# A change to a kernel

A Trainium2 kernel in raw Bass. Each change is traced through the code before it is run; then its result is given, and at the end why.

## The inputs

The reference program's inputs, by name, type and shape:

~~~text
x: float32 [100000, 64]
src: int32 [50000]
dst: int32 [50000]
edge_attr_32: float32 [50000, 32]
L1_gnn_W1n: float32 [64, 128]
L1_gnn_b1n: float32 [128]
L1_gnn_W2n: float32 [128, 64]
L1_gnn_b2n: float32 [64]
L1_gnn_W1e: float32 [32, 64]
L1_gnn_b1e: float32 [64]
L1_gnn_W2e: float32 [64, 64]
L1_gnn_b2e: float32 [64]
L1_gnn_res_w: float32 [1]
L1_gnn_dp_scale: float32 [1]
L1_gnn_gamma: float32 [64]
L1_gnn_beta: float32 [64]
~~~

## The kernel

This version passes the check below. Parts that the changes do not touch are left out, as marked.

~~~python
from contextlib import ExitStack
import concourse.bass as bass
from concourse import mybir
F32 = mybir.dt.float32
F16 = mybir.dt.float16
I32 = mybir.dt.int32
ALU = mybir.AluOpType
ACT = mybir.ActivationFunctionType
AX_X = mybir.AxisListType.X
P = 128
C = 64
CE = 32
N = 100000
E0 = 50000
T = 392
E = T * P
NC = 784
NP = NC * P
PADKEY = NP - 1
G = 7
NG = T // G
GC = G * C
NLO = 256
NHI = NP // NLO
ZROW = E
TROWS = E + P
SKIP = float(1 << 20)
# ... lines 28 to 31 left out
DCH = 28
NDC = NC // DCH
RW = 4
DW = RW + C
GR = 4
NGR = T // GR
TG = 14
NTR = NGR // TG
# ... lines 40 to 46 left out
    def next(self):
        self.n += 1
        self.previous = len(self.names)
        self.names = {}
    def sem(self, name):
        if name not in self.names:
            pool, k = self.sets[self.n % 2], len(self.names)
            if k == len(pool):
                pool.append(self.ctx.enter_context(self.nc.semaphore(f"phase{self.n % 2}_{k}")))
            self.names[name] = pool[k]
        return self.names[name]
    def landed(self, name, total):
        if name not in self.kept:
            self.kept[name] = Landed(self.ctx.enter_context(self.nc.semaphore(name)))
        return self.kept[name].next(total)
    def clear_previous(self, sp):
        for s in self.sets[1 - self.n % 2][:self.previous]:
            sp.sem_clear(s)
class Landed:
    def __init__(self, sem):
        self.sem, self.at, self.end = sem, 0, 0
    def next(self, total):
        self.at, self.end = self.end, self.end + total
        return self
def wait_apart(eng, passed, *waits):
    for sem, value in waits:
        eng.wait_ge(sem, value)
    eng.sem_inc(passed, 1)
class Chain:
    def __init__(self, eng, sem, base=0):
        self.eng, self.sem, self.base, self.n = eng, sem, base, 0
    def do(self, ins):
        ins.then_inc(self.sem, 1)
        self.n += 1
    def wait(self):
        self.eng.wait_ge(self.sem, self.base + self.n)
def turns(eng, n, body, last_apart=False):
    body(0)
    with eng.Fori(1, n - last_apart) as i:
        body(i)
    if last_apart:
        body(n - 1)
def later(i):
    return not isinstance(i, int) or i > 0
def reused(i, b, n):
    return later(i) or b >= n
def bcast(ap, n):
    return ap.unsqueeze(2).to_broadcast([ap.shape[0], ap.shape[1], n])
def program(nc, x, src, dst, attr_t, w1n, b1n, w2n, b2n, w1e, b1e, w2e, b2e, res_w, dp_scale, gamma, beta, out):
    with ExitStack() as ctx:
        def sb(name, shape, dt=F32):
            return ctx.enter_context(nc.sbuf_tensor(name, shape, dt))
        def psum(name, shape):
            return ctx.enter_context(nc.psum_tensor(name, shape, F32))
        def dram(name, shape):
            return nc.dram_tensor(name, shape, F32).ap()
        ph = Phase(nc, ctx)
        lowrow = [nc.dram_tensor(f"lowrow{a}", [E], F16).ap() for a in range(2)]
        node_tab = dram("node_tab", [NP, 4])
        s_rec = dram("s_rec", [E, DW])
        xn = dram("xn", [E, C])
        fe_nat = dram("fe_nat", [E, C])
        d_rec = dram("d_rec", [E, DW])
# ... lines 110 to 117 stand in the diff
        ones = sb("ones", [P, P])
        strict16 = sb("strict16", [P, P], F16)
# ... lines 120 to 126 stand in the diff
        beta_b = sb("beta_b", [P, C])
        key = sb("key", [P, 2, T])
        rank = sb("rank", [P, 2, T])
        skey_col = sb("skey_col", [P, 2, T])
        rdeg = sb("rdeg", [P, 2, T])
        TS = T + 2 * G
# ... lines 133 to 136 left out
        end_idx = sb("end_idx", [P, 2, TS], I32)
        scat_idx = sb("scat_idx", [P, 2, TS], I32)
        acc = sb("acc", [P, T, C])
# ... lines 140 to 166 left out
        cursor = [0]
# ... lines 168 to 182 left out
        class Norm:
# ... lines 184 to 207 left out
            def root(self, act, k):
                act.wait_ge(self.s_var, k + 1)
                nc.scalar.activation(self.r, self.r, ACT.Sqrt).then_inc(self.s_root, 1)
            def shift(self, dve, k):
                dve.wait_ge(self.s_root, k + 1)
                nc.vector.scalar_tensor_tensor(self.b, self.m, -0.5, self.r, ALU.mult, ALU.mult
                                               ).then_inc(self.s_shift, 1)
            def apply(self, act, rows, to, func, k, cols=None):
                cols = range(self.n) if cols is None else cols
# ... lines 217 to 224 left out
            def done(self, eng, k):
                eng.wait_ge(self.s_out, k + 1)
        def keys():
            ph.next()
            s_in, s_conv, s_low, s_turn, s_col, s_row, s_iota = (
                ph.sem(n) for n in ("k_in", "k_conv", "k_low", "k_turn", "k_col", "k_row", "k_iota"))
            s_zero, s_clear, s_const, s_par = (ph.sem(n) for n in ("k_zero", "k_clear", "k_const", "k_par"))
# ... lines 232 to 239 left out
            with nc.Block() as block:
                @block.sync
                def _(sp):
                    ph.clear_previous(sp)
                    for a, arr in enumerate((src, dst)):
                        sp.dma_start(raw[:, a, :].rearrange("p (b e) -> p b e", b=NTB),
                                     arr.rearrange("(b p e) -> p b e", b=NTB, p=TB)).then_inc(s_in, 16)
                    sp.dma_start(res_col[:], res_w.unsqueeze(0).to_broadcast([P, 1])).then_inc(s_par, 16)
                    sp.dma_start(dp_col[:], dp_scale.unsqueeze(0).to_broadcast([P, 1])).then_inc(s_par, 16)
# ... lines 249 to 268 stand in the diff
                    pool.wait_ge(s_const, 4)
                    for m, op, fill in ((ident, ALU.not_equal, 1.0), (strict, ALU.is_gt, 0.0)):
                        nc.gpsimd.affine_select(out=m[:], in_=m[:], compare_op=op, fill=fill, base=0,
                                                pattern=[[1, P]], channel_multiplier=-1).then_inc(s_const, 1)
# ... lines 273 to 279 stand in the diff
                    nc.vector.tensor_scalar(low, raw, NLO - 1, None, ALU.bitwise_and).then_inc(s_low, 1)
                    nc.vector.tensor_copy(rowf, raw).then_inc(s_conv, 1)
                    dve.wait_ge(s_low, 1)
# ... lines 283 to 305 left out
                def _(pe):
                    pe.wait_ge(s_conv, 3)
                    pe.wait_ge(s_const, 6)
                    for a in range(2):
                        for j, rows in enumerate((rowf, rowl)):
                            for b in range(NTB):
                                nc.tensor.transpose(bank[2 * a + j][:, b * TB:(b + 1) * TB],
                                                    rows[:, a, b * P:(b + 1) * P], ident[0:TB, 0:TB]
# ... lines 314 to 321 stand in the diff
            tab = take(NC, 4)
            XR = 4
            xr = [take(G, C) for _ in range(XR)]
            s_xin = [ph.landed(f"t_xin{b}", 16 * G * (XT // G // XR)).sem for b in range(XR)]
            s_xst = [ph.sem(f"t_xst{b}") for b in range(XR)]
            xview = xn.rearrange("(g k p) d -> g p k d", k=G, p=P)
            def turn_of(body):
                def turn(i):
                    for b in range(2):
                        for a in range(2):
                            body(i, b, a, i * 4 + b * 2 + a)
                return turn
            with nc.Block() as block:
# ... lines 335 to 344 left out
                def _(pool):
                    for g in range(XT // G):
# ... lines 347 to 349 left out
                        for k in range(G):
                            t = g * G + k
                            nc.gpsimd.indirect_dma_start(
                                xr[b][:, k, :], None, x,
# ... lines 354 to 365 stand in the diff
                    def hot(i, b, a, n):
                        if reused(i, b, 1):
                            dve.wait_ge(s_used, n - 1)
# ... lines 369 to 374 left out
                        ins.then_inc(s_hot, 1)
# ... lines 376 to 398 left out
                    for a in range(2):
                        for k, ps in ((0, bank[a]), (1, bank[6 + a])):
                            cols = slice(k * NHI, (k + 1) * NHI)
# ... lines 402 to 428 left out
        def ranks():
# ... lines 430 to 441 left out
            b1, b2 = take(1), take(C)
            at = [take(GR * P, parts=2 * CE) for _ in range(2)]
            zb, hid = take(GR * P), take(GR * P)
            fe = [take(GR, 2, C) for _ in range(2)]
            s_rec_in = [take(G, DW) for _ in range(G)]
            pos, lastp, any_ = take(T), take(T), take(T)
            s_build, s_big, s_rest, s_sum, s_x, s_pick, s_own = (
                [ph.sem(f"r_{n}{a}") for a in range(2)] for n in ("build", "big", "rest", "sum", "x", "pick", "own"))
            s_row = [[ph.sem(f"r_row{a}{b}") for b in range(2)] for a in range(2)]
            s_clear, s_w, s_z, s_zb, s_hid, s_mm, s_ft = (
                ph.sem("e_" + n) for n in ("clear", "w", "z", "zb", "hid", "mm", "ft"))
            s_at, s_fst = ([ph.sem(f"e_{n}{b}") for b in range(2)] for n in ("at", "fst"))
# ... lines 454 to 460 stand in the diff
            def each(a, i, body):
                for b in range(TG):
                    body(a, i, b, i * TG + b)
            def loops(eng, a, body, last_apart=False):
                turns(eng, NTR, lambda i: each(a, i, body), last_apart)
            with nc.Block() as block:
                @block.sync
                def _(sp):
                    ph.clear_previous(sp)
                    sp.wait_ge(s_clear, 2)
# ... lines 471 to 475 left out
                    def load(a, i, b, g):
                        if reused(i, b, 2):
                            sp.wait_ge(s_build[a], g - 1)
                        elif a:
                            sp.wait_ge(s_build[0], NGR)
                        sp.dma_start(rows16[b % 2], lowrow[a].unsqueeze(0)[:, bass.ds(g * (GR * P), GR * P)]
                                     .to_broadcast([P, GR * P])).then_inc(s_row[a][b % 2], 16)
# ... lines 483 to 530 left out
                def _(act):
# ... lines 532 to 548 left out
                    def record(i, b):
# ... lines 550 to 553 left out
                        act.dma_start(s_rec_in[r][:, :, RW:DW], xview[s]).then_inc(s_xr[r], 16)
# ... lines 555 to 561 left out
                    with act.Fori(1, FROM) as i:
                        each(1, i, split)
                    act.wait_ge(s_ready, 1)
                    act.wait_ge(s_xst, 16)
# ... lines 566 to 571 stand in the diff
                        pe.wait_ge(s_build[a], g + 1)
                        later_group = reused(i, b, 1)
# ... lines 574 to 621 left out
                def _(dve):
                    def own(a, i, b, g):
# ... lines 624 to 629 stand in the diff
                        t = bass.ds(g * GR + k, 1)
                        nc.vector.tensor_scalar(low_hot[b % 2][:, k, :], steps16[:, 0:NLO], low_col[:, a, t], None, ALU.is_equal)
                        nc.vector.tensor_scalar(high_hot[b % 2][:, k, :], steps16[:], high_col[:, a, t], None, ALU.is_equal)
                        nc.vector.tensor_scalar(same[b % 2][k], rows16[b % 2][:, k * P:GR * P], low_col[:, a, t], None, ALU.is_equal
                                                ).then_inc(s_own[a], 1)
                    def close(a, i, b, g):
# ... lines 636 to 638 left out
                        dve.wait_ge(s_own[a], g * GR + GR)
# ... lines 640 to 642 left out
                    def remain(a, i, b, g):
                        dve.wait_ge(s_big[a], g + 1)
                        for h in range(2):
                            ins = nc.vector.tensor_tensor(rest[(b + 1) % 2][:, h, :], bank[2 * a + h][:, 0:NHI],
                                                          big[(b + 1) % 2][:, h, :], ALU.subtract)
                        ins.then_inc(s_rest[a], 1)
                    def pick(a, i, b, g, k):
                        n = g * GR + k
                        dve.wait_ge(s_x[a], n + 1)
                        nc.vector.scalar_tensor_tensor(junk[k], bank[4 + k][:, 0:NHI], 1.0, high_hot[b % 2][:, k, :], ALU.mult, ALU.mult,
                                                       accum_out=rank[:, a, bass.ds(n, 1)]).then_inc(s_pick[a], 1)
# ... lines 654 to 667 stand in the diff
                        if isinstance(i, int):
                            return (i * TG + b + 1) // TG, (b + 1) % TG, g + 1
                        return (i, b + 1, g + 1) if b < TG - 1 else (i + 1, 0, g + 1)
# ... lines 671 to 689 left out
                    def assemble(a, rec, put):
                        c = asm
                        base, deg = looked[:, a, :, 2 * a], looked[:, a, :, 2 * a + 1]
# ... lines 693 to 743 left out
        class Sums:
# ... lines 745 to 756 left out
            def load(self, sp, i, b, g):
                if reused(i, b, 2):
                    sp.wait_ge(*self.summed(g - 1))
                elif b == 0:
                    sp.wait_ge(self.s_zero, 2)
                sp.dma_start(self.join_row[b % 2], joins[self.a].unsqueeze(0)[:, bass.ds(g * (G * P), G * P)]
                             ).then_inc(self.s_join[b % 2], 16)
# ... lines 764 to 789 left out
            def summed(self, n):
                return self.s_in, n * G
# ... lines 792 to 797 left out
        NB = 4
        TURN = 8
        NT = NG // TURN
        DH = DCH // 2
        assert NT * TURN == NG and NDC == 4 * NT and DH == 2 * G
        class Order:
# ... lines 804 to 811 left out
            def fetch(self, act):
                act.dma_start(self.meta, self.rec[:, 0:RW].rearrange("(t p) f -> p t f", p=P)).then_inc(self.s_in, 16)
            def fields(self, dve):
# ... lines 815 to 817 left out
                dve.wait_ge(self.s_in, 16)
                above = rdeg[:, a, :]
                c.do(nc.vector.tensor_scalar(above, m[:, :, 0], SKIP, None, ALU.is_ge))
                c.wait()
                c.do(nc.vector.scalar_tensor_tensor(skey_col[:, a, :], above, -SKIP, m[:, :, 0], ALU.mult, ALU.add))
# ... lines 823 to 829 stand in the diff
                    c.do(nc.vector.tensor_copy(src_idx[:, 0:T], m[:, :, 2]))
                    c.do(nc.vector.memset(src_idx[:, T:TS], 0))
                    c.do(nc.vector.memset(dst_idx[:, T:TS], 0))
                    c.do(nc.vector.tensor_copy(dst_idx[:, 0:T], skey_col[:, 1, :]))
                c.wait()
            def spot(self, b):
                return bank[b // 2][0:TB, 256 + b % 2 * P:256 + (b % 2 + 1) * P]
            def turn(self, pe):
                pe.wait_ge(self.s_dve, 2)
                for b in range(NTB):
                    nc.tensor.transpose(self.spot(b), skey_col[:, self.a, b * TB:(b + 1) * TB], ident[:]
                                        ).then_inc(self.s_turn, 1)
                pe.wait_ge(self.s_rows, NTB)
# ... lines 843 to 866 left out
            def landed(self, eng):
                eng.wait_ge(self.s_put, 32)
        def first_hop():
            ph.next()
            RD, NB = G, 4
            s_kr = [ph.sem(f"h_kr{b}") for b in range(2)]
            s_rec_in = [ph.sem(f"h_rec{b}") for b in range(NB)]
            s_st = [ph.sem(f"h_st{b}") for b in range(2)]
            s_dve, s_sel, s_tab, s_acc = (ph.sem(n) for n in ("h_dve", "h_sel", "h_tab", "h_acc"))
# ... lines 876 to 878 left out
            rec = [take(G, DW) for _ in range(NB)]
# ... lines 880 to 882 left out
            tb = [take(G, C) for _ in range(2)]
            sums = Sums("h", 0, [(2 * b, 2 * b + 1) for b in range(NB)])
            ln = Norm("h", G)
# ... lines 886 to 888 left out
            sview = s_rec.rearrange("(g k p) f -> g p k f", k=G, p=P)
# ... lines 890 to 894 left out
            with nc.Block() as block:
                @block.sync
                def _(sp):
                    ph.clear_previous(sp)
                    def d_record(g):
                        r, u = g % RD, g // RD
                        if u:
# ... lines 902 to 919 stand in the diff
                def _(pool):
                    for g in range(NG):
                        r, u = g % RD, g // RD
# ... lines 923 to 928 left out
                    for p in put_d:
                        pool.wait_ge(p.sem, p.end)
                @block.scalar
                def _(act):
# ... lines 933 to 936 left out
                    def group(i, b, g):
                        for k in range(G):
                            sums.hand_on(act, i, b, g, k)
                            if g + 1 < NG:
                                if k == 0:
                                    ln.root(act, g + 1)
                                rows = got[(b + 1) % NB]
# ... lines 944 to 966 left out
                def _(dve):
# ... lines 968 to 971 left out
                    def post(g):
                        b2 = g % 2
# ... lines 974 to 980 left out
                    def statistics(g):
                        dve.wait_ge(s_rec_in[g % NB], g // NB * 16 + 16)
# ... lines 983 to 985 left out
                    for g in range(NG):
                        dve.wait_ge(s_kr[g % 2], g // 2 * 16 + 16)
                        if g >= 2:
                            dve.wait_ge(*sums.summed(g - 1))
                        select(0, g, kr[g % 2], sel[g % 2], s_sel)
                        if g + 1 < NG:
                            statistics(g + 1)
                        if g:
# ... lines 994 to 1007 stand in the diff
            got = [take(G, C) for _ in range(NB)]
# ... lines 1009 to 1022 stand in the diff
                        body(i, b, i * TURN + b)
                turns(eng, NT, turn)
            def turn_of(body):
                def turn(i):
                    for b in range(TURN):
                        body(i, b, i * TURN + b)
# ... lines 1029 to 1058 left out
            def uses(i, b, n):
                return i * (TURN // n) + b // n
            with nc.Block() as block:
# ... lines 1062 to 1072 stand in the diff
                                sp.wait_ge(s_nfree[f], i)
                            sp.dma_start(cur[f], v1[f][i + dense * NT]).then_inc(s_nin[f], 16)
                        if dense is not None and 2 <= b < 4 and later(i):
                            sp.wait_ge(s_ndone[f], i)
                            sp.dma_start(vo[f][i + (dense * NT - 1)], res[f]).then_inc(s_nout[f], 16)
                    groups(sp, load)
                    if dense is not None:
                        for f in range(2):
                            sp.wait_ge(s_ndone[f], NT)
                            sp.dma_start(vo[f][dense * NT + NT - 1], res[f]).then_inc(s_nout[f], 16)
                        for f in range(2):
                            sp.wait_ge(s_nout[f], 16 * NT)
                @block.scalar
                def _(act):
                    if to_table is not None:
                        view = to_table[0:E, :].rearrange("(g k p) d -> g p k d", k=G, p=P)
                    def store(i, b, g):
                        if to_table is not None:
                            act.wait_ge(s_tab, g * 2)
                            act.dma_start(view[g - 1], tb[(b - 1) % 2]).then_inc(s_st[(b - 1) % 2], 16)
                    def apply_stage(i, b, rows):
# ... lines 1094 to 1102 stand in the diff
                                nln[b % 2].root(act, i * 4 + b // 2)
                            if k == 3 and reused(i, b, 1):
                                store(i, b, g)
                    if order is not None:
                        act_turns(act, turn_of(group))
                    else:
                        groups(act, group)
                    sums.hand_on(act, NT, 0, NG, 0)
# ... lines 1111 to 1129 stand in the diff
                            wait_apart(pool, passed, sums.summed(g - (NB - 1)))
                        for k in range(G):
                            t = g * G + k
                            nc.gpsimd.indirect_dma_start(
# ... lines 1134 to 1146 stand in the diff
                        pe.wait_ge(s_sel, g + 1)
                        if reused(i, b, NB):
                            pe.wait_ge(s_acc, g * 2 - 2 * (NB - 1))
                        pe.wait_ge(got_in[b % NB].sem, uses(i, b, NB) * (16 * G) + (got_in[b % NB].at + 16 * G))
# ... lines 1151 to 1156 left out
                def _(dve):
                    def post(i, b, g):
                        b2, cols = b % 2, bass.ds(g * G, G)
                        dve.wait_ge(*sums.summed(g + 1))
                        if to_table is not None:
                            if reused(i, b, 2):
                                dve.wait_ge(s_st[b2], uses(i, b, 2) * 16)
                            for c, (ps, rd) in enumerate(sums.halves(b, g, rdeg[:, a, :])):
                                nc.vector.tensor_tensor(tb[b2][:, c:G:2, :], ps, bcast(rd, C), ALU.mult
                                                        ).then_inc(s_tab, 1)
# ... lines 1167 to 1179 stand in the diff
                                                       ).then_inc(s_ndone[f], 1)
                    def stage_of_chunk(i, f, s, c):
                        k = i * 4 + s
# ... lines 1183 to 1202 left out
                        else:
                            c.do(nc.vector.scalar_tensor_tensor(res[f], h[f], 0.25, res[f], ALU.mult, ALU.add))
                            c.wait()
                        nln[f].stats(c, res[f], k)
                    def rows_in(i, b):
                        dve.wait_ge(got_in[b % NB].sem, uses(i, b, NB) * (16 * G) + (got_in[b % NB].at + 16 * G))
                    def turn(i):
                        nd = [Chain(dve, s_ndve[f], i * (4 + 4 * Norm.STEPS)) for f in range(2)]
                        for b in range(TURN):
                            g = i * TURN + b
                            dve.wait_ge(s_kr[b % 2], uses(i, b, 2) * 16 + 16)
                            if reused(i, b, 2):
                                dve.wait_ge(*sums.summed(g - 1))
                            select(a, g, kr[b % 2], sel[b % 2], s_sel)
# ... lines 1217 to 1228 stand in the diff
                    if order is not None:
                        dve_turns(dve, turn)
                    else:
                        turns(dve, NT, turn)
# ... lines 1233 to 1304 stand in the diff
            s_fe = [ph.sem(f"m_fe{b}") for b in range(2)]
            s_st = [ph.sem(f"m_st{b}") for b in range(2)]
            got_in = [ph.landed(f"got{b}", 16 * 2 * G * NT) for b in range(TURN)]
# ... lines 1308 to 1312 left out
            w1, w2, b1, b2 = take(P, parts=C), take(C), take(1), take(C)
# ... lines 1314 to 1321 left out
            flat = acc[:].rearrange("p t d -> p (t d)")
            def room(k, width):
# ... lines 1324 to 1327 left out
            sums = Sums("m", 1, [(5, 6)])
# ... lines 1329 to 1333 left out
            def slots(eng, body):
                def turn(i):
                    for b in range(TURN):
                        body(i, b, i * TURN + b)
# ... lines 1338 to 1358 left out
                    def turn(i):
                        for b in range(TURN):
                            load(i, b, i * TURN + b)
# ... lines 1362 to 1373 left out
                    def turn(i):
                        for b in range(TURN):
                            gather(i, b, i * TURN + b)
# ... lines 1377 to 1520 left out
        DG = 2 * G
        ND = T // DG
        def between(update, final):
# ... lines 1524 to 1541 left out
                def turn(i):
                    for b in range(4):
                        body(i, b, i * 4 + b)
                turns(eng, ND // 4, turn)
            with nc.Block() as block:
                @block.sync
                def _(sp):
                    ph.clear_previous(sp)
                    def load(i, b, g):
                        if later(i):
                            sp.wait_ge(s_st[b], i * stores + at[b])
                        sp.dma_start(cur[b], vx[g]).then_inc(s_in[b], 16)
                    groups(sp, load)
# ... lines 1555 to 1580 left out
                    def back(b, g):
                        cols = bass.ds(g * DG, DG)
                        ln.done(dve, g)
                        nc.vector.tensor_tensor(acc[:, cols, :], h[b % 2], bcast(sqd[:, cols], C), ALU.mult
                                                ).then_inc(s_h, 1)
                        nc.vector.tensor_tensor(y[b], h[b % 2], bcast(isq[:, cols], C), ALU.mult
                                                ).then_inc(s_done, 1)
# ... lines 1588 to 1596 left out
                def _(act):
                    nc.scalar.activation(isq, rdeg[:, 1, :], ACT.Sqrt).then_inc(s_cols, 1)
                    def store(b, g):
                        act.wait_ge(s_done, g + 1)
                        act.dma_start(vt[g], y[b]).then_inc(s_st[b], 16)
                        if update:
                            act.dma_start(vx[g], cur[b]).then_inc(s_st[b], 16)
# ... lines 1604 to 1615 left out
                if final:
                    @block.gpsimd
                    def _(pool):
                        def scatter(i, b, g):
                            wait_apart(pool, ph.sem("passed_pool"), (s_done, g + 1))
                            for k in range(DG):
                                nc.gpsimd.indirect_dma_start(
                                    out, bass.IndirectOffsetOnAxis(ap=sidx[b][:, k:k + 1], axis=0),
                                    cur[b][:, k, :], None, bounds_check=NP - 1, oob_is_err=False).then_inc(s_st[b], 16)
                        groups(pool, scatter)
                        for b in range(4):
                            pool.wait_ge(s_st[b], put_out[b].end)
        keys()
# ... lines 1629 to 1637 stand in the diff
            hop(1, table[0], end_idx[:, 1, :], to_table=table[1], dense=0 if layer == 2 else 3)
            hop(1, table[1], end_idx[:, 1, :], to_table=table[0], dense=1 if layer == 2 else None)
            hop(1, table[0], end_idx[:, 1, :], dense=2 if layer == 2 else None)
# ... lines 1641 to 1665 left out
~~~

## The check

Each version is built for the chip and then run in the instruction-level simulator with its race detector on. The run must end, and the outputs must be finite and agree with the reference within bounds. A version can fail by a data race, a semaphore race, a deadlock, NaN or inf, wrong values, a read of memory that it has not written, or a refusal by the build. The simulator fills memory that was never written with NaN and refuses most reads of bytes that still belong to an earlier tile. The race detector takes semaphore waits and drains, with what follows from them, as order. Queue order serves between TensorE's matmuls and transposes, except in the row-tile case below; on another engine it does not order a compute instruction's write after an earlier compute instruction's read, whatever the distance. It also counts as data races, when nothing orders them, two engines on one PSUM bank and 32-partition quadrant, reads included; two matmuls from different row tiles of one tiling mode into one bank and quadrant; and two Pool instructions in which different Q7 cores both read or both write the same 16 partitions, the cores being counted from each operand's start partition. A wait on an engine's compute instruction covers its earlier compute instructions. Most reads of SBUF or PSUM bytes last written under another tensor's name are refused, padding included.

## Change 1, to the kernel above

~~~diff
--- before.py
+++ after.py
@@ -110,8 +110,7 @@
         skey = [dram(f"skey{a}", [E]) for a in range(2)]
         joins = [dram(f"joins{a}", [E]) for a in range(2)]
         table = [dram(f"table{a}", [TROWS, C]) for a in range(2)]
-        z0 = dram("z0", [NP, C])
-        x1 = dram("x1", [NP, C])
+        x1 = dram("x1", [NP + P, C])
         xd = dram("xd", [E, C])
         ident = sb("ident", [P, P])
         strict = sb("strict", [P, P])
@@ -120,7 +119,8 @@
         steps16 = sb("steps16", [P, NHI], F16)
         lane_col = sb("lane_col", [P, 2])
         ones_row = sb("ones_row", [1, P])
-        zeros = sb("zeros", [P, NC])
+        zeros = sb("zeros", [P, C])
+        spare = sb("spare", [P, T], I32)
         res_col = sb("res_col", [P, 1])
         dp_col = sb("dp_col", [P, 1])
         gamma_b = sb("gamma_b", [P, C])
@@ -249,20 +249,21 @@
                     sp.dma_start(gamma_b[:], gamma.unsqueeze(0).to_broadcast([P, C])).then_inc(s_par, 16)
                     sp.dma_start(beta_b[:], beta.unsqueeze(0).to_broadcast([P, C])).then_inc(s_par, 16)
                     sp.wait_ge(s_zero, 1)
-                    for t in table:
-                        sp.dma_start(t[ZROW:ZROW + P, :], zeros[:, 0:C]).then_inc(s_clear, 16)
+                    for t in (table[0][ZROW:ZROW + P, :], table[1][ZROW:ZROW + P, :], x1[NP:NP + P, :]):
+                        sp.dma_start(t, zeros[:]).then_inc(s_clear, 16)
                     sp.wait_ge(s_conv, 3)
                     for a in range(2):
                         sp.dma_start(lowrow[a].rearrange("(b p e) -> p b e", b=NTB, p=TB),
                                      row16[:, a, :].rearrange("p (b e) -> p b e", b=NTB)).then_inc(s_row, 16)
                     sp.wait_ge(s_row, 32)
-                    sp.wait_ge(s_clear, 32)
+                    sp.wait_ge(s_clear, 48)
                     sp.wait_ge(s_par, 64)
                 @block.gpsimd
                 def _(pool):
                     nc.gpsimd.memset(zeros[:], 0.0).then_inc(s_zero, 1)
                     nc.gpsimd.iota(whole, [[1, NHI]], base=0, channel_multiplier=0).then_inc(s_iota, 1)
                     nc.gpsimd.iota(lane, [[P, 2]], base=0, channel_multiplier=1).then_inc(s_iota, 1)
+                    nc.gpsimd.iota(spare[:], [[0, T]], base=NP, channel_multiplier=1).then_inc(s_iota, 1)
                     nc.gpsimd.memset(ident[:], 0.0).then_inc(s_const, 1)
                     for m in (strict, ones_row, ones):
                         nc.gpsimd.memset(m[:], 1.0).then_inc(s_const, 1)
@@ -273,7 +274,7 @@
                     pool.wait_ge(s_const, 6)
                 @block.vector
                 def _(dve):
-                    dve.wait_ge(s_iota, 2)
+                    dve.wait_ge(s_iota, 3)
                     nc.vector.tensor_copy(steps16[:], whole)
                     nc.vector.tensor_copy(lane_col[:], lane)
                     dve.wait_ge(s_in, 32)
@@ -314,8 +315,7 @@
                                                     ).then_inc(s_turn, 1)
         def tables():
             ph.next()
-            s_hot, s_used, s_dve, s_pe, s_out, s_clear = (
-                ph.sem(n) for n in ("t_hot", "t_used", "t_dve", "t_pe", "t_out", "t_clear"))
+            s_hot, s_used, s_dve, s_pe, s_out = (ph.sem(n) for n in ("t_hot", "t_used", "t_dve", "t_pe", "t_out"))
             cursor[0] = 0
             cnt = take(2, NC)
             tot = [take(2, NHI) for _ in range(3)]
@@ -354,12 +354,8 @@
                                 bass.IndirectOffsetOnAxis(ap=dst_idx[:, t:t + 1], axis=0)).then_inc(s_xin[b], 16)
                 @block.scalar
                 def _(act):
-                    z = z0.rearrange("(p c) d -> p (c d)", p=P)
-                    for k in range(C):
-                        act.dma_start(z[:, k * NC:(k + 1) * NC], zeros[:]).then_inc(s_clear, 16)
                     act.wait_ge(s_dve, 20)
                     act.dma_start(node_tab.rearrange("(p c) f -> p c f", p=P), tab).then_inc(s_out, 16)
-                    act.wait_ge(s_clear, 16 * C)
                     act.wait_ge(s_out, 16)
                 @block.vector
                 def _(dve):
@@ -454,7 +450,7 @@
             s_asm, s_ready, s_rc = (ph.sem("d_" + n) for n in ("asm", "ready", "rc"))
             s_xr = [ph.sem(f"d_xr{b}") for b in range(G)]
             put_s = [ph.landed(f"d_puts{b}", 16 * G * (NG // G)) for b in range(G)]
-            FROM = NTR - NG // TG
+            FROM = NTR - NG // TG + 1
             NBAT = NGR // 2
             fview = fe_nat.rearrange("(m r k p) d -> m r p k d", r=2, k=GR, p=P)
             xview = xn.rearrange("(g k p) d -> g p k d", k=G, p=P)
@@ -566,6 +562,8 @@
                     both(FROM)
                     with act.Fori(FROM + 1, NTR) as i:
                         both(i)
+                    for b in range(TG):
+                        record(NTR, b)
                 @block.tensor
                 def _(pe):
                     def group(a, i, b, g):
@@ -624,6 +622,7 @@
                         dve.wait_ge(s_row[a][b % 2], i * (TG // 2 * 16) + (b // 2 * 16 + 16))
                         if reused(i, b, 2):
                             dve.wait_ge(s_x[a], (g - 1) * GR)
+                            dve.wait_ge(s_pick[a], (g - 1) * GR)
                         elif a and b == 0:
                             dve.wait_ge(s_x[0], T)
                     def build(a, i, b, g, k):
@@ -654,14 +653,15 @@
                     def step(a, i, b, g):
                         if ahead(i, b):
                             own(a, *after_of(i, b, g))
-                        for k in range(GR):
-                            if ahead(i, b):
+                            build(a, *after_of(i, b, g), 0)
+                        remain(a, i, b, g)
+                        pick(a, i, b, g, 0)
+                        if ahead(i, b):
+                            for k in range(1, GR):
                                 build(a, *after_of(i, b, g), k)
+                            close(a, *after_of(i, b, g))
+                        for k in range(1, GR):
                             pick(a, i, b, g, k)
-                            if k == 0:
-                                remain(a, i, b, g)
-                        if ahead(i, b):
-                            close(a, *after_of(i, b, g))
                     def ahead(i, b):
                         return not isinstance(i, int) or i * TG + b < NGR - 1
                     def after_of(i, b, g):
@@ -823,7 +823,19 @@
                 c.wait()
                 c.do(nc.vector.reciprocal(rdeg[:, a, :], m[:, :, 1]))
                 c.do(nc.vector.tensor_copy(end_idx[:, a, 0:T], m[:, :, 3]))
-                c.do(nc.vector.tensor_copy(scat_idx[:, a, 0:T], m[:, :, 0]))
+                if a:
+                    c.do(nc.vector.tensor_copy(scat_idx[:, a, 0:T], m[:, :, 0]))
+                else:
+                    own = m[:, :, 2]
+                    c.do(nc.vector.tensor_copy(own, spare[:]))
+                    c.wait()
+                    c.do(nc.vector.tensor_tensor(own, own, skey_col[:, a, :], ALU.subtract))
+                    c.wait()
+                    c.do(nc.vector.tensor_scalar(m[:, :, 0], m[:, :, 0], SKIP, None, ALU.is_ge))
+                    c.wait()
+                    c.do(nc.vector.tensor_tensor(own, own, m[:, :, 0], ALU.mult))
+                    c.wait()
+                    c.do(nc.vector.tensor_tensor(scat_idx[:, a, 0:T], own, skey_col[:, a, :], ALU.add))
                 c.do(nc.vector.memset(end_idx[:, a, T:TS], 0))
                 c.do(nc.vector.memset(scat_idx[:, a, T:TS], 0))
                 if a:
@@ -902,18 +914,23 @@
                             sp.wait_ge(put_d[r].sem, 16 * G * u)
                         sp.dma_start(drec[r][:, :, RW:DW], fview[g]).then_inc(s_drec[r], 16)
                         sp.dma_start(drec[r][:, :, 0:RW], d_meta[:, g * G:(g + 1) * G, :]).then_inc(s_drec[r], 16)
+                    def rows(g):
+                        if g >= NB:
+                            sp.wait_ge(*sums.summed(g - (NB - 1)))
+                        sp.dma_start(rec[g % NB], sview[g]).then_inc(s_rec_in[g % NB], 16)
                     def load(i, b, g):
-                        if g + 2 * RD < NG:
-                            d_record(g + 2 * RD)
                         if g >= 2:
                             sp.wait_ge(s_sel, g - 1)
                         load_keys(sp, 0, g, kr[b % 2], s_kr[b % 2])
                         sums.load(sp, i, b, g)
-                        if g >= NB:
-                            sp.wait_ge(*sums.summed(g - (NB - 1)))
-                        sp.dma_start(rec[b % NB], sview[g]).then_inc(s_rec_in[b % NB], 16)
+                        if g + 2 < NG:
+                            rows(g + 2)
+                        if g + 2 * RD < NG:
+                            d_record(g + 2 * RD)
                     for g in range(2 * RD):
                         d_record(g)
+                    rows(0)
+                    rows(1)
                     order.landed(sp)
                     groups(sp, load)
                 @block.gpsimd
@@ -994,14 +1011,15 @@
                             post(g - 1)
                     post(NG - 1)
                     dve.wait_ge(s_acc, 2 * NG)
-        def hop(a, source, idx, to_table=None, to_nodes=None, dense=None, ordered=None):
+        def hop(a, source, idx, to_table=None, to_nodes=None, dense=None, ordered=None, base=None):
             ph.next()
             s_kr = [ph.sem(f"h_kr{b}") for b in range(2)]
             got_in = [ph.landed(f"got{b}", 16 * G * (NG // NB)) for b in range(NB)]
             s_st = [ph.sem(f"h_st{b}") for b in range(2)]
-            put_out = [ph.landed(f"put{b}", 16 * G * (NG // 2) if to_nodes is not None else 0) for b in range(2)]
-            s_sel, s_tab, s_acc, s_scat, s_sidx = (
-                ph.sem(n) for n in ("h_sel", "h_tab", "h_acc", "h_scat", "h_sidx"))
+            put_out = ph.landed("put_nodes", 16 * T if to_nodes is not None else 0)
+            s_sel, s_tab, s_acc, s_scat, s_bdone, s_bdve = (
+                ph.sem(n) for n in ("h_sel", "h_tab", "h_acc", "h_scat", "b_done", "b_dve"))
+            s_bin, s_bst = ([ph.sem(f"{n}{f}") for f in range(2)] for n in ("b_in", "b_st"))
             s_nin, s_nfree, s_ndone, s_nout, s_ndve = (
                 [ph.sem(f"{n}{f}") for f in range(2)] for n in ("n_in", "n_free", "n_done", "n_stored", "n_dve"))
             cursor[0] = 0
@@ -1009,14 +1027,18 @@
             kr = [take(G, P) for _ in range(2)]
             sel = [take(G, P) for _ in range(2)]
             tb = [take(G, C) for _ in range(2)]
-            sidx = [take(G, dt=I32) for _ in range(2)]
             sums = Sums("h", a, [(2 * b, 2 * b + 1) for b in range(NB)])
+            if base is not None:
+                bcur, bh = [take(DH, C) for _ in range(2)], take(DH, C)
+                bln = Norm("nb", DH)
+                vx, v1b = (t.rearrange("(p j c) d -> j p c d", p=P, c=DH) for t in (x, x1[0:NP, :]))
+                first_chunk = base * (NG // 2)
             order = Order(ordered) if ordered is not None else None
             if dense is not None:
                 cur, h, res = ([take(DH, C) for _ in range(2)] for _ in range(3))
                 nln = [Norm(f"nl{f}", DH) for f in range(2)]
                 gb, bb = (t[:].unsqueeze(1).to_broadcast([P, DH, C]) for t in (gamma_b, beta_b))
-                v1, vo = ([t[:, :, f * DH:(f + 1) * DH, :] for f in range(2)] for t in node_chunks()[2:])
+                v1, vo = ([t[:, :, f * DH:(f + 1) * DH, :] for f in range(2)] for t in node_chunks())
             def groups(eng, body):
                 def turn(i):
                     for b in range(TURN):
@@ -1062,11 +1084,18 @@
                 @block.sync
                 def _(sp):
                     ph.clear_previous(sp)
+                    def load_base(i, m):
+                        f = m % 2
+                        if reused(i, m, 2):
+                            sp.wait_ge(s_bst[f], i * 32 + m // 2 * 16)
+                        sp.dma_start(bcur[f], vx[i * 4 + (m + first_chunk)]).then_inc(s_bin[f], 16)
                     def load(i, b, g):
                         if reused(i, b, 2):
                             sp.wait_ge(s_sel, g - 1)
                         load_keys(sp, a, g, kr[b % 2], s_kr[b % 2])
                         sums.load(sp, i, b, g)
+                        if base is not None and b % 2 == 0:
+                            load_base(i, b // 2)
                         f = b % 2
                         if dense is not None and b < 2:
                             if later(i):
@@ -1094,9 +1123,26 @@
                         f, s = b % 2, b // 2 % 4
                         of, func = ((cur, ACT.Relu), (h, ACT.Identity), (res, ACT.Relu), (res, ACT.Relu))[s]
                         nln[f].apply(act, of[f], h[f], func, i * 4 + b // 2, rows)
+                    def store_base(i, m):
+                        act.wait_ge(s_bdone, i * 4 + (m + 1))
+                        act.dma_start(v1b[i * 4 + (m + first_chunk)], bcur[m % 2]).then_inc(s_bst[m % 2], 16)
+                    def base_rows(i, b, k):
+                        m = b // 2
+                        if k == 0:
+                            bln.root(act, i * 4 + m)
+                            if reused(i, m, 1):
+                                if m:
+                                    store_base(i, m - 1)
+                                else:
+                                    store_base(i - 1, 3)
+                        if k == 0 and reused(i, m, 1):
+                            act.wait_ge(s_bdone, i * 4 + m)
+                        bln.apply(act, bcur[m % 2], bh, ACT.Relu, i * 4 + m, range(2 * k, 2 * k + 2))
                     def group(i, b, g):
                         for k in range(G):
                             sums.hand_on(act, i, b, g, k)
+                            if base is not None and b % 2:
+                                base_rows(i, b, k)
                             if dense is not None and (b or later(i)):
                                 apply_stage(i, b - 1, range(2 * k, 2 * k + 2))
                             if dense is not None and k == G - 2:
@@ -1111,19 +1157,16 @@
                     if dense is not None:
                         apply_stage(NT, -1, range(DH))
                     store(NT, 0, NG)
+                    if base is not None:
+                        store_base(NT - 1, 3)
+                        for f in range(2):
+                            act.wait_ge(s_bst[f], 16 * (NG // 4))
                     if to_table is not None:
                         for b in range(2):
                             act.wait_ge(s_st[b], 16 * (NG // 2))
                 @block.gpsimd
                 def _(pool):
                     passed = ph.sem("passed_pool")
-                    def scatter(g, b):
-                        wait_apart(pool, passed, (s_scat, g + 1))
-                        for k in range(G):
-                            nc.gpsimd.indirect_dma_start(
-                                to_nodes, bass.IndirectOffsetOnAxis(ap=sidx[b][:, k:k + 1], axis=0),
-                                tb[b][:, k, :], None, bounds_check=NP - 1, oob_is_err=False
-                            ).then_inc(put_out[b].sem, 16)
                     for g in range(NG):
                         b = g % NB
                         if g >= NB:
@@ -1134,13 +1177,17 @@
                                 got[b][:, k, :], None, source,
                                 bass.IndirectOffsetOnAxis(ap=idx[:, t:t + 1], axis=0)
                             ).then_inc(got_in[b].sem, 16)
-                        if to_nodes is not None and g >= 2:
-                            scatter(g - 2, g % 2)
                     if to_nodes is not None:
-                        for b in range(2):
-                            scatter(NG - 2 + b, b)
-                        for b in range(2):
-                            pool.wait_ge(put_out[b].sem, put_out[b].end)
+                        for f in range(2):
+                            pool.wait_ge(s_bst[f], 16 * (NG // 4))
+                        for g in range(NG):
+                            pool.wait_ge(s_scat, g + 1)
+                            for k in range(G):
+                                t = g * G + k
+                                nc.gpsimd.indirect_dma_start(
+                                    to_nodes, bass.IndirectOffsetOnAxis(ap=scat_idx[:, a, t:t + 1], axis=0),
+                                    acc[:, t, :], None, compute_op=ALU.add).then_inc(put_out.sem, 16)
+                        pool.wait_ge(put_out.sem, put_out.end)
                 @block.tensor
                 def _(pe):
                     def sum_group(i, b, g):
@@ -1167,13 +1214,18 @@
                         for ps, ac in sums.halves(b, g, acc):
                             nc.vector.tensor_tensor(ac, ac, ps, ALU.add).then_inc(s_acc, 1)
                         if to_nodes is not None:
-                            if reused(i, b, 2):
-                                dve.wait_ge(put_out[b2].sem, uses(i, b, 2) * (16 * G) + put_out[b2].at)
                             dve.wait_ge(s_acc, g * 2 + 2)
-                            nc.vector.tensor_scalar(sidx[b2], scat_idx[:, a, cols], 1.0, None, ALU.mult
-                                                    ).then_inc(s_sidx, 1)
-                            nc.vector.tensor_tensor(tb[b2], acc[:, cols, :], bcast(rdeg[:, a, cols], C), ALU.mult
-                                                    ).then_inc(s_scat, 1)
+                            nc.vector.scalar_tensor_tensor(acc[:, cols, :], acc[:, cols, :], 0.25,
+                                                           bcast(rdeg[:, a, cols], C), ALU.mult, ALU.mult
+                                                           ).then_inc(s_scat, 1)
+                    def base_stats(i, m):
+                        f, n = m % 2, i * 4 + m
+                        dve.wait_ge(s_bin[f], i * 32 + (m // 2 * 16 + 16))
+                        bln.stats(Chain(dve, s_bdve, n * Norm.STEPS), bcur[f], n)
+                    def base_sum(i, m):
+                        bln.done(dve, i * 4 + m)
+                        nc.vector.scalar_tensor_tensor(bcur[m % 2], bh, 0.25, bcur[m % 2], ALU.mult, ALU.add
+                                                       ).then_inc(s_bdone, 1)
                     def finish_chunk(i, f):
                         nln[f].done(dve, i * 4 + 3)
                         nc.vector.scalar_tensor_tensor(res[f], h[f], 0.25, res[f], ALU.mult, ALU.add
@@ -1217,12 +1269,21 @@
                             if dense is not None and (b or later(i)):
                                 nln[(b - 1) % 2].shift(dve, i * 4 + (b - 1) // 2)
                             rows_in(i, b)
+                            if base is not None and b % 2:
+                                bln.shift(dve, i * 4 + b // 2)
+                            if base is not None and b % 2 == 0 and (b or later(i)):
+                                if b:
+                                    base_sum(i, b // 2 - 1)
+                                else:
+                                    base_sum(i - 1, 3)
                             if dense is not None:
                                 stage_of_chunk(i, b % 2, b // 2, nd[b % 2])
                             if b:
                                 post(i, b - 1, g - 1)
                             elif later(i):
                                 post(i - 1, TURN - 1, g - 1)
+                            if base is not None and b % 2 == 0:
+                                base_stats(i, b // 2)
                         if dense is not None:
                             assert all(c.n == 4 + 4 * Norm.STEPS for c in nd)
                     sums.start(dve)
@@ -1233,72 +1294,14 @@
                     if dense is not None:
                         nln[1].shift(dve, NT * 4 - 1)
                     post(NT - 1, TURN - 1, NG - 1)
+                    if base is not None:
+                        base_sum(NT - 1, 3)
                     if dense is not None:
                         for f in range(2):
                             finish_chunk(NT - 1, f)
                     dve.wait_ge(s_acc, 2 * NG)
         def node_chunks():
-            return [t.rearrange("(p j c) d -> j p c d", p=P, c=DCH) for t in (x, z0, x1, out)]
-        def nodes_after_first():
-            ph.next()
-            s_in = [ph.sem(f"n_in{b}") for b in range(4)]
-            s_out = [ph.sem(f"n_out{b}") for b in range(4)]
-            s_dve, s_done, s_add = (ph.sem(n) for n in ("n_dve", "n_done", "n_add"))
-            cursor[0] = 0
-            flat = acc[:].rearrange("p t d -> p (t d)")
-            room = [flat[:, k * DCH * C:(k + 1) * DCH * C].rearrange("p (r d) -> p r d", d=C) for k in range(10)]
-            cur, zz, h = room[0:4], room[4:8], room[8:10]
-            ln = Norm("n", DCH)
-            vx, vz, v1, _ = node_chunks()
-            def chunks(eng, body):
-                def turn(i):
-                    for b in range(4):
-                        body(i, b, i * 4 + b)
-                turns(eng, NDC // 4, turn)
-            with nc.Block() as block:
-                @block.sync
-                def _(sp):
-                    ph.clear_previous(sp)
-                    def load(i, b, j):
-                        if later(i):
-                            sp.wait_ge(s_out[b], i * 16)
-                        sp.dma_start(cur[b], vx[j]).then_inc(s_in[b], 16)
-                        sp.dma_start(zz[b], vz[j]).then_inc(s_in[b], 16)
-                    chunks(sp, load)
-                @block.vector
-                def _(dve):
-                    def front(i, b, j):
-                        dve.wait_ge(s_in[b], i * 32 + 32)
-                        ln.stats(Chain(dve, s_dve, j * Norm.STEPS), cur[b], j)
-                        ln.shift(dve, j)
-                    def back(b, j):
-                        ln.done(dve, j)
-                        nc.vector.tensor_tensor(h[b % 2], h[b % 2], zz[b], ALU.add).then_inc(s_add, 1)
-                        dve.wait_ge(s_add, j + 1)
-                        nc.vector.scalar_tensor_tensor(cur[b], h[b % 2], 0.25, cur[b], ALU.mult, ALU.add
-                                                       ).then_inc(s_done, 1)
-                    def chunk(i, b, j):
-                        front(i, b, j)
-                        if reused(i, b, 1):
-                            back((b - 1) % 4, j - 1)
-                    chunks(dve, chunk)
-                    back(3, NDC - 1)
-                @block.scalar
-                def _(act):
-                    def store(b, j):
-                        act.wait_ge(s_done, j + 1)
-                        act.dma_start(v1[j], cur[b]).then_inc(s_out[b], 16)
-                    def chunk(i, b, j):
-                        ln.root(act, j)
-                        if reused(i, b, 2):
-                            act.wait_ge(s_done, j - 1)
-                        ln.apply(act, cur[b], h[b % 2], ACT.Relu, j)
-                        if reused(i, b, 1):
-                            store((b - 1) % 4, j - 1)
-                    chunks(act, chunk)
-                    store(3, NDC - 1)
-                    for b in range(4):
-                        act.wait_ge(s_out[b], 16 * (NDC // 4))
+            return [t.rearrange("(p j c) d -> j p c d", p=P, c=DCH) for t in (x1[0:NP, :], out)]
         def mlp_layer():
             ph.next()
             s_kr = [ph.sem(f"m_kr{b}") for b in range(2)]
@@ -1629,9 +1632,8 @@
         tables()
         ranks()
         first_hop()
-        hop(0, table[0], end_idx[:, 0, :], to_table=table[1], ordered=1)
-        hop(0, table[1], end_idx[:, 0, :], to_nodes=z0)
-        nodes_after_first()
+        hop(0, table[0], end_idx[:, 0, :], to_table=table[1], ordered=1, base=0)
+        hop(0, table[1], end_idx[:, 0, :], to_nodes=x1, base=1)
         mlp_layer()
         for layer in (2, 3):
             between(layer == 3, False)
~~~

### Trace

1. The diff in order.
   - z0 is dropped; x1 grows to NP + P rows.
   - `zeros` shrinks to [P, C]; `spare` [P, T] I32 is added.
   - keys(): three clears, `s_clear` 48, a third iota, `s_iota` 3.
   - tables(): the z0 clears and `t_clear` go.
   - ranks(): FROM moves up by one with a record tail; `own` waits on `s_pick`; `step` is reordered.
   - Order.fields: side 0 builds `scat_idx` from `spare`.
   - first_hop: `rec` loads run two groups ahead.
   - hop: `base` work (bcur, bh, Norm "nb", b_* semaphores); the node scatter becomes an accumulate from `acc` after all gathers.
   - nodes_after_first goes; the calls change.

2. keys(). Are all bytes of the clears written first? `zeros` is memset whole and SP waits `s_zero` 1. Three DMAs of 16 give 48. `spare` holds NP + p, counted in `s_iota`; its first reader is DVE in first_hop, after this block, and `dve.wait_ge(s_iota, 3)` covers it. x1[NP:NP+P] is therefore 0, so a later add does not meet unwritten bytes there.

3. ranks, record. NTR = 98/14 = 7 and NG/TG = 4, so FROM goes from 3 to 4. Split runs turns 1..3, `both` 4, 5, 6, and the tail records 7: records 4, 5, 6, 7 are four turns of 14, 56 groups. The record body is partly left out, so its index arithmetic cannot be read; the count fits.

4. ranks, step. `own` for group g+1 waits `s_pick` ≥ g*4. When step g runs, picks of groups 0..g-1 are issued, exactly g*4, so no hang. That closes build(g+1) over `high_hot`, last read by pick(g-1). Does the earlier `remain` write `rest[(b+1)%2]` over a live read? Its old reader is x(g-1); `own` waits `s_x` ≥ g*4. At g = 97 there is no `own`, but picks of group 96 waited `s_x` up to 388. At side 1, group 0, pick 97 of side 0 waited 392. Slot 1 of `high_hot` on side 1 is written after close(1, 0) waited on `s_own`, which covers the older picks. Closed.

5. Order.fields for side 0. A non-end edge carries key + SKIP. The new lines give own = NP + p - key, times 1 or 0, plus key. All values are below 2^24, hence exact. Result: the key for a run end, NP + p for every other edge. The waits separate each dependent pair; m[:, :, 0] is overwritten after the `c.wait()` that follows the `skey_col` computation. Field 2 is reused only when `a` is 0, where `src_idx` is not built.

6. first_hop. load(g) calls rows(g+2), which waits summed(g-1). `sums.load` waits the same value at that point, so no new cycle. Slot (g+2)%4 was last used by group g-2, covered by summed(g-1). rows(0) and rows(1) read `s_rec` from the previous phase, as `Order.fetch` may. `d_record` only moves behind; its waits are on Pool puts.

7. hop, base chunks. 56 chunks of 14*128 = 1792 rows give 100352 = NP; 28 per hop, 14 per slot.
   - i=0, m=0: load at b=0, stats at DVE b=0, root and apply on ACT at b=1, `base_sum` at b=2, store at b=3.
   - m=2 load at b=4 waits `s_bst[0]` ≥ 16, given by that store.
   - i=1, m=0 waits 32: stores m=0 and m=2.
   - i=1, m=1 at b=2 waits 32 on slot 1: m=1, and m=3 stored at b=1 of this turn.
   - The last store is m=3 of turn NT-1, then 16*14 = 224 per slot.
   Could ACT and DVE wait in a circle? DVE shift at odd b waits root, which ACT issues after hand_on(g, 0); that needs select(g-1) and the rows of group g-1, both ahead of shift on DVE. No circle. bh is rewritten only after `s_bdone` ≥ i*4+m.

8. hop, arithmetic. Before: x + 0.25*(relu + z). Now x + 0.25*relu in x1, then += acc*0.25*rdeg at run ends. Equal up to rounding. The in-place `acc` write follows `s_acc` g*2+2, and the scatter waits `s_scat` g+1. Both base halves have landed: the first hop waits on ACT at its end, the second on Pool through `s_bst` 224.

9. The accumulating scatter. Each of 392 DMAs writes x1 rows chosen by `scat_idx[:, 0, t]`. Within one DMA, can a row repeat? Run ends are unique nodes and the others are NP + p with distinct p, so no. Across DMAs? Row NP + p is named by every column in which partition p is not a run end. The former `bounds_check=NP - 1` dropped those entries; the new call has none and sends them into range. Concretely, padded edges fill sorted positions 50000..50175 with key NP-1, assuming the padding that PADKEY suggests: all but the last are non-ends. Those are t=390, p=80..127 and t=391, p=0..126, so x1[NP+80..NP+126] are named by both DMAs. About ten thousand duplicate keys add many more.

10. Does anything order them? Pool waits `s_scat`, which concerns `acc`, and the only wait on `put_out.sem` is after the last DMA. The Trainium skill's DMA page says that two DMAs through the same queue are not ordered, and that an accumulate beside another access of the same bytes needs the earlier one's semaphore. Seven k in a group run with no wait between them at all. The spare rows' values do not reach an output, so the numbers would hold; the overlap remains an unordered read-modify-write in DRAM. The earlier scatter named disjoint rows only, so its success does not settle this one. How finely the detector follows indirect rows is not printed.

11. Spaces. `zeros` and `spare` together shrink by 1312 bytes. bcur and bh take 10752, less than the 21504 of the dense buffers in other hops. The arena total cannot be formed.

12. Weighing. The other hunks close by counted waits. What stays open is step 9: repeated accumulates into x1[NP + p], unordered between DMAs on every schedule. The doubt is whether the detector charges indirect accumulates of one queue against each other. The forecast is a data race on those rows, held with moderate confidence.

Verdict before the run: it fails with a data race (chance of passing: 48 in 100).

### Result

The version failed with a data race.

~~~text
RaceCondition: Single-core race (core 0)
READ(x1) without proper synchronization with prior op WRITE(x1) that updates put_nodes to 16, but this READ only waited on put_nodes >= 0. Both are SDMA packets (numbered per (queue, engine) ring, over the whole run, in the order their producers registered them): prior is packet #2744 on SWDGE queue 0 (qPoolDynamic) engine 0; current is packet #2745 on SWDGE queue 0 (qPoolDynamic) engine 0: same ring (engine 0), but no packet from #2744 up to (not including) #2745 carries DMB, and a bit on the later packet itself orders nothing before it. Remedy: DMB on the earlier packet (or one between them) [cut]
Prior Instruction I-35147 :  PL DMACopy out=[dt.float32@x1_set:[[64, 100480], [1, 64]]] in=[dt.float32@acc_set:[[25088, 128], [1, 64]], dt.int32@scat_idx_set:[[812, 128], [1, 1]], R[Pool_last_index_35145]] queue=qPoolDynamic mode=Copy oob_is_err=True cce_op=AluOpType.add single_packet=False ant_dge_precooked=False  update:S[put_nodes]+=16
Current Instruction I-35150 :  PL DMACopy out=[dt.float32@x1_set:[[64, 100480], [1, 64]]] in=[dt.float32@acc_set+64:[[25088, 128], [1, 64]], dt.int32@scat_idx_set+1:[[812, 128], [1, 1]], R[Pool_last_index_35148]] queue=qPoolDynamic mode=Copy oob_is_err=True cce_op=AluOpType.add single_packet=False ant_dge_precooked=False  update:S[put_nodes]+=16
~~~

## Trying a fix

Steps 9 and 10 found it: I-35147 and I-35150 are the accumulates for t=0 and t=1. The later READ(x1) waited only on `put_nodes` >= 0, not the earlier one's 16. Each accumulate needs its predecessor's full count, across groups too.

~~~diff
--- before.py
+++ after.py
@@ -1185,4 +1185,6 @@
                             for k in range(G):
                                 t = g * G + k
+                                if t:
+                                    pool.wait_ge(put_out.sem, put_out.at + 16 * t)
                                 nc.gpsimd.indirect_dma_start(
                                     to_nodes, bass.IndirectOffsetOnAxis(ap=scat_idx[:, a, t:t + 1], axis=0),
~~~

Before DMA t exactly 16*t increments have been issued, so each wait can be met and means that every earlier accumulate landed; that closes repeats inside and between groups. The last wait stays at 16*392 = 6272. No memory or semaphore is added. DVE never waits on `put_nodes`, so no circle arises. What remains is a fault in a later phase, since the first run stopped at t=1. Chance of passing: 85 in 100.

The patched version passed the check.

The run confirms that a full-count wait before each accumulate after the first satisfies the check, and that no further fault stopped it; the patched version was not run on a chip. The patch cures the fault and leaves the rest of the change standing. It gives up the overlap between accumulates, also for pairs that name disjoint rows. The printed lines show no other accumulate to mend.

## Why change 1 failed

The deciding rule is in the message and the Trainium skill's DMA page alike: ring order does not order an accumulate's read after an earlier write. Before the change, `bounds_check=NP - 1` dropped the skipped entries and, if each node has one run end, the remaining plain writes named distinct rows. On a chip additions could be lost, but on the same condition only in rows from NP up; the printed views read `x1[0:NP, :]`, so by the printed lines outputs stay intact.

The trace in hindsight. The forecast of the trace was right. Steps 9 and 10 decided it, and both hold on the overlap. The result settles step 12's doubt: the detector does charge indirect accumulates on one queue, even on one ring. Whether it follows the actual rows is not shown by the patched version, which orders every accumulate, nor by the message, which prints no row. Step 9's padded-key example and "About ten thousand duplicate keys" rest on unprinted inputs, and that skipped edges are the non-ends rests on left-out lines, as does step 3's record indexing. Step 10's claim that the spare rows reach no output rests partly on phases whose bodies are left out. The patched version passed, so no second fault showed.

To carry over. When a bounds-dropped scatter becomes an indirect accumulate with spare rows, check that its indices, the dummy ones included, are distinct within each DMA, and that they are also distinct across all DMAs in flight or that a full-count completion wait stands between those that share a row. Whether distinct rows alone would satisfy this check is not shown by the run.
